# A change to a kernel

A Trainium2 kernel in raw Bass for eight cores. Each change is traced through the code before it is run; then its result is given, and at the end why.

## The inputs

From the reference program:

~~~python
kernel_name = 'mk_macaron_d1_jaxref_r4_f9b17d'
~~~

The reference program's inputs, by name, type and shape, before any split over the cores:

~~~text
L0_attn_x: float32 [4, 512, 512]
L0_attn_Wq: float32 [2048, 512]
L0_attn_Wk: float32 [2048, 512]
L0_attn_Wv: float32 [2048, 512]
L0_attn_Wa: float32 [2048, 512]
L0_attn_ba: float32 [2048]
L0_attn_Wb: float32 [16, 512]
L0_attn_bb: float32 [16]
L0_attn_qconv_w: float32 [2048, 4]
L0_attn_qconv_b: float32 [2048]
L0_attn_kconv_w: float32 [2048, 4]
L0_attn_kconv_b: float32 [2048]
L0_attn_vconv_w: float32 [2048, 4]
L0_attn_vconv_b: float32 [2048]
L0_attn_Wg: float32 [2048, 512]
L0_attn_Wo: float32 [512, 2048]
L0_attn_ln_w: float32 [128]
L0_attn_ln_b: float32 [128]
L0_ffn_lut: float32 [16]
L0_ffn_gate_idx: int32 [1376, 512]
L0_ffn_up_idx: int32 [1376, 512]
L0_ffn_down_idx: int32 [512, 1376]
~~~

## The kernel

This version passes the check below. Parts that the changes do not touch are left out, as marked.

~~~python
from contextlib import ExitStack
import concourse.bass as bass
from concourse import mybir
F32 = mybir.dt.float32
F32R = mybir.dt.float32r
BF16 = mybir.dt.bfloat16
I32 = mybir.dt.int32
U8 = mybir.dt.uint8
U16 = mybir.dt.uint16
ALU = mybir.AluOpType
ACT = mybir.ActivationFunctionType
CORES = 8
P = 128
B, T, HID = 4, 512, 512
H, D, K = 16, 128, 4
N = H
INTER, LUT = 1376, 16
KH = HID // P
# ... lines 19 to 22 left out
TL = T * B // CORES
TO = TL // P
SUP, BLK = 32, 8
NB = SUP // BLK
NSUP = T // SUP
# ... lines 28 to 30 left out
GU_AT = [2 * KH * P * o for o in range(OT)]
GU = sum(2 * KH * rows(o) for o in range(OT))
WD = OT * HID
def mid(ap, axis, n):
# ... lines 35 to 37 left out
    return a.broadcast_to(shape)
def after(eng, sem, n):
    if n > 0:
        eng.wait_ge(sem, n)
class Space:
    def __init__(self, nc, ctx, tag):
        self.nc, self.ctx, self.tag = nc, ctx, tag
    def sb(self, name, shape, dt=F32):
        return self.ctx.enter_context(self.nc.sbuf_tensor(f"{self.tag}_{name}", shape, dt))
# ... lines 47 to 51 left out
    def sems(self, name, n):
        return [self.sem(f"{name}{j}") for j in range(n)]
# ... lines 54 to 58 left out
def row_stats(dve, x, n, st, mv, ve, stats):
# ... lines 60 to 65 left out
    dve.tensor_scalar(ve[:, :], mv[:, :, 1], EPS, None, ALU.add).then_inc(stats, 1)
def row_norm(dve, x, n, mv, rstd, xn, xn_done):
    for t in range(n):
        dve.tensor_scalar(xn[:, t, :], x[:, t, :], mv[:, t, 0:1], rstd[:, t:t + 1], ALU.subtract, ALU.mult)\
# ... lines 70 to 74 left out
def quantised_ffn(nc, xt, ident, x, lut, idx_d, gu_d, wd_d, W, w, w_in):
    with ExitStack() as ctx:
        s_ = Space(nc, ctx, "f1")
# ... lines 78 to 102 left out
        idx_in = s_.sems("idx_in", 2)
# ... lines 104 to 114 left out
        stored = s_.sems("stored", 2)
# ... lines 116 to 148 left out
        def _(sp):
# ... lines 150 to 153 left out
            sp.dma_start(lut_sb[:, :], lut.rearrange("(o k) -> o k", o=1).broadcast_to([P, LUT])).then_inc(lut_in, 16)
# ... lines 155 to 157 left out
            for p in range(1, PIECES + 1):
# ... lines 159 to 164 left out
                if p == 1:
                    for h in range(2):
                        sp.dma_start(w[h][:, :, :, :], W[h]).then_inc(w_in[h], 16)
# ... lines 168 to 207 left out
        def _(act):
            def shifted(out, src, scale, by):
                b = SHIFTS.index(by)
                return act.activation(out, src, ACT.Identity, bias=shift[:, b:b + 1], scale=scale)
# ... lines 212 to 259 left out
        def _(dve):
# ... lines 261 to 286 left out
            def hidden(o):
# ... lines 288 to 290 left out
                dve.tensor_tensor(hT[0:m, o, :], sil[0:m, :], pu[0:m, :], ALU.mult).then_inc(h_done, 1)
# ... lines 292 to 312 left out
            for t in range(TT):
                dve.wait_ge(o_done, TT * (WP - 1) + t + 1)
                dve.scalar_tensor_tensor(xt[:, t, :], po[t][:, :], 0.5, xt[:, t, :], ALU.mult, ALU.add).then_inc(y_done, 1)
MATS = "kvqag"
BACK = K // 2 * 2
def projections(nc, xt, ident, w, w_in, x1, live, k_d, v_d, a_d, q_d, g_d, b_d, W, cw_d, ba, Wb, bb):
    with ExitStack() as ctx:
        s_ = Space(nc, ctx, "pr")
# ... lines 321 to 345 left out
        out = s_.sems("out", 2)
# ... lines 347 to 353 left out
        UNITS = [(h, m) for h in range(H) for m in MATS]
        NCONV, NSIG = 3, 2
        def cols(m):
# ... lines 357 to 363 left out
        def conv_of(n):
            yt = y[conv_no(n) % RY]
            src = yt[:, BACK:BACK + TL] if UNITS[n][1] == "q" else yt[:, :]
            return src.rearrange("p (c t) -> p c t", t=SUP)
        block = ctx.enter_context(nc.Block())
        @block.sync
        def _(sp):
            sp.dma_start(wb[:, :, :], Wb.rearrange("(k p) h -> p k h", p=P)).then_inc(par_in, 16)
            sp.dma_start(bbc[:, :], bb.rearrange("(h o) -> h o", o=1)).then_inc(par_in, 16)
            sp.dma_start(liv[:, :], live.rearrange("(o t) -> o t", o=1).broadcast_to([H, T])).then_inc(par_in, 16)
# ... lines 374 to 380 left out
            for i in range(H // HC):
                hs = slice(i * HC, (i + 1) * HC)
# ... lines 383 to 406 left out
        def _(pe):
# ... lines 408 to 420 left out
            for n, (h, m) in enumerate(UNITS):
# ... lines 422 to 428 left out
                lo, hi = cols(m)
                i = MATS.index(m)
                passes = [(p[h % 2][:, i, k, :], q[:, k, lo:hi]) for k in range(KH) for p, q in ((wl, xh), (wh, xl), (wh, xh))]
                for j, (p, q) in enumerate(passes):
                    last = pe.matmul(pp[n % RP][:, 0:hi - lo], p, q, start=(j == 0), stop=(j == len(passes) - 1))
                last.then_inc(proj_done, 1)
        @block.scalar
        def _(act):
            def load_w(h):
                after(act, wl_done, M * (h - 1))
                act.dma_start(w[h % 2][:, :, :, :], W[h]).then_inc(w_in[h % 2], 16)
# ... lines 440 to 456 left out
            for n, (h, m) in enumerate(UNITS):
# ... lines 458 to 460 left out
                lo, hi = cols(m)
                p = pp[n % RP][:, 0:hi - lo]
                if m in "kvq":
                    i = MATS.index(m)
                    after(act, silu_done, conv_no(n) - RY + 1)
                    act.activation(y[conv_no(n) % RY][:, 0:hi - lo], p, ACT.Identity,
# ... lines 467 to 481 left out
        def _(dve):
# ... lines 483 to 491 left out
            dve.tensor_tensor(be[:, 0, :], be[:, 1, :], liv[:, :], ALU.mult).then_inc(b_done, 1)
            dve.wait_ge(b_done, 1)
            dve.tensor_scalar(be[:, 1, :], be[:, 0, :], -1.0 / D, None, ALU.mult).then_inc(b_done, 1)
            def silu(n):
                dve.wait_ge(gate_done, conv_no(n) + 1)
                r = res_of(*UNITS[n])
                dve.tensor_tensor(r, r, conv_of(n), ALU.mult).then_inc(silu_done, 1)
            for n, (h, m) in enumerate(UNITS):
                if m not in "kvq":
                    if m == "a":
                        silu(n - 1)
                    continue
                i, lo, hi = MATS.index(m), *cols(m)
                wdt = hi - lo
                c = conv_no(n)
                yt, p = y[c % RY], pp[n % RP]
                dve.wait_ge(conv_open, c + 1)
                for j in range(1, K):
                    if j > 1:
                        dve.wait_ge(taps, (K - 2) * c + j - 1)
                    ins = dve.scalar_tensor_tensor(yt[:, j:wdt], p[:, 0:wdt - j], cw[:, h, i, K - 1 - j:K - j], yt[:, j:wdt],
                                                   ALU.mult, ALU.add)
                    ins.then_inc(taps if j < K - 1 else conv_done, 1)
                if m != MATS[0]:
                    silu(n - 1)
def scan(nc, k_d, v_d, a_d, q_d, b_d, o, al_d):
    with ExitStack() as ctx:
        s_ = Space(nc, ctx, "sc")
        GR = 2
        HG = N // GR
        HEADS = [slice(g * HG, (g + 1) * HG) for g in range(GR)]
        TILE = P // SUP
        TG = HG // TILE
        CB = HG * BLK
        two = lambda name, shape: [s_.sb(f"{name}{u}", shape) for u in range(2)]
        k, v, a = (two(x, [P, N, SUP]) for x in "kva")
        b = two("b", [P, 2, N, SUP])
        kbq = two("kbq", [P, 2, N, SUP])
        r = two("r", [P, N, SUP])
        Dp = two("Dp", [P, NB, N, BLK + 1, BLK + 1])
        suf = two("suf", [P, NB + 1, N])
        KROW = [N * sum(BLK - 1 - i for i in range(s)) for s in range(BLK)]
        QROW = [N * sum(BLK - i for i in range(s)) for s in range(BLK + 1)]
        KP, QP = KROW[BLK - 1], QROW[BLK]
        kk = s_.sb("kk", [P, NB, KP])
        G = two("G", [P, NB, KP])
# ... lines 538 to 544 stand in the diff
        wS = two("wS", [CB, D])
        wF = two("wF", [P, TG, D])
        X = [s_.sb(f"X{g}", [CB, NB - 1, 2, HG * (SUP - BLK)]) for g in range(GR)]
        kx = s_.sb("kx", [P, NB, N, BLK])
        XF = [s_.sb(f"XF{g}", [P, TG, 2, TILE * SUP]) for g in range(GR)]
        kS = two("kS", [P, GR * TG, D])
        S = two("S", [P, HG, D])
        aT = s_.sb("aT", [N, D])
        Ab = s_.sb("Ab", [P, N, D])
        ident = s_.sb("ident", [P, P])
        ones = s_.sb("ones", [P, P])
        busy = s_.sb("busy", [P, 512], BF16)
        mask = s_.sb("mask", [CB, HG])
        mask_t = s_.sb("mask_t", [P, TILE])
        pG = s_.ps("pG")
        pZ = s_.ps("pZ", GR)
        pC = s_.ps("pC", GR)
        pX = s_.ps("pX")
        pT = s_.ps("pT")
# ... lines 564 to 577 stand in the diff
        def is_q(c):
            return c >= QSUP
        def nq(c):
            return max(0, c - QSUP)
        def loads(c):
            return 16 * sum(5 if is_q(i) else 4 for i in range(c % 2, c + 1, 2))
        def blocks(ap):
            return ap.rearrange("p n (j t) -> p j n t", j=NB)
        CH = 2 * BLK
        CHAIN = NB * CH
        DP = BLK + NB
        XS = GR * (NB - 1)
        XALL = XS + GR
        ROWS = TILE
        WFS = 2
        LAST = NSUP - 1
        al_no = lambda c: GR + (2 * GR + 1) * c
        kt_no = lambda c, g: g if c == 0 else al_no(c - 1) + 1 + g
        wf_no = lambda c, g: al_no(c) + 1 + GR + g
        def x_no(c, p):
            return p if c == 0 else XS + XALL * (c - 1) + p + min(p // 2, GR)
        def xf_no(c, g):
            return x_no(c + 1, 2 * g + 1) + 1
        K_AT, Q_AT = {1: 0, 2: 1, 4: 2, 5: 3}, {0: 0, 1: 1, 2: 2, 3: 3, 4: 4}
        def grams(c, p):
            qs = [("q", c, Q_AT[p])] if p in Q_AT and is_q(c) else []
            ks = [("k", c + 1, K_AT[p])] if p in K_AT and c < LAST else []
            return qs + ks
        GRAMS = [("k", 0, j) for j in range(NB)] + [m for c in range(NSUP) for p in range(XALL if c < LAST else XS) for m in grams(c, p)]
        G_NO = {m: i for i, m in enumerate(GRAMS)}
        def gram_bank(m):
            kind, c, i = m
            if kind == "k":
                return kk[:, i, :], G[c % 2][:, i, :], pG[:, 0:KP]
            if i == 0:
                return kq[:, :, 0:QROW[1]], Gq[c % 2][:, :, 0:QROW[1]], pG[:, :].rearrange("p (j x) -> p j x", j=NB)
            return kq[:, i - 1, QROW[1]:], Gq[c % 2][:, i - 1, QROW[1]:], pG[:, 0:QP - QROW[1]]
        def pc(g, c, j):
# ... lines 616 to 621 stand in the diff
            return pZ[g][:, :].rearrange("p (i n t) -> p i n t", i=2, t=SUP)
        FILL_START, FILL_CROSS = 8, 3
        FILLS, FILLQ = (4, 4, 4, 4, 4, 4, 8, 12), (2, 1, 0, 0, 0, 0, 4, 7)
        UPDATES = ({7: ((0, 0), (0, 1)), 0: ((0, 2), (0, 3)), 1: ((1, 0), (1, 1)), 2: ((1, 2), (1, 3))},
                   {7: [(0, i) for i in range(TILE)], 1: [(1, i) for i in range(TILE)]})
        def updates(c, p):
            of = c if p >= XS else c - 1
            return [(of, i, r_) for i, r_ in UPDATES[is_q(of)].get(p, ()) if 0 <= of < LAST - 1]
        def keys(eng, c):
            u = c % 2
            eng.wait_ge(in_done[u], loads(c))
            if c >= 2:
                eng.wait_ge(x_mm, x_no(c - 2, XS - 1) + 1)
                if c >= 3:
                    eng.wait_ge(x_mm, xf_no(c - 3, GR - 1) + 1)
                for g in range(GR):
                    after(eng, z_mm[g], c - 2)
            eng.tensor_tensor(kbq[u][:, 0, :, :], k[u][:, :, :], b[u][:, 1, :, :], ALU.mult).then_inc(kb_done, 1)
            eng.wait_ge(kb_done, c + 1)
            if c:
                eng.wait_ge(G_mm, G_NO["k", c - 1, NB - 1] + 1)
            kv, kbv = blocks(k[u][:, :, :]), blocks(kbq[u][:, 0, :, :])
            for s in range(BLK - 1):
                m = BLK - 1 - s
                ins = eng.tensor_tensor(kk[:, :, KROW[s]:KROW[s + 1]].rearrange("p j (n t) -> p j n t", n=N),
                                         kbv[:, :, :, s + 1:], kv[:, :, :, s:s + 1].broadcast_to([P, NB, N, m]), ALU.mult)
            ins.then_inc(kk_done, 1)
        @block.sync
        def _(sp):
            def load(c):
                u = c % 2
                if c >= 2:
                    sp.wait_ge(kk_done, c - 1)
                    sp.wait_ge(dp_step, DP * (c - 1))
                    sp.wait_ge(r_done, c - 1)
                    sp.wait_ge(kx_done, c - 1)
                    sp.wait_ge(x_mm, xf_no(c - 2, GR - 1) + 1)
                    sp.wait_ge(t_mm, kt_no(c - 2, GR - 1) + 1)
                    if is_q(c - 2):
                        sp.wait_ge(kq_done, nq(c - 1))
                        for g in range(GR):
                            sp.wait_ge(z_mm[g], c - 1)
                for dst, src in ((k, k_d), (a, a_d), (v, v_d)):
                    sp.dma_start(dst[u][:, :, :], src[:, c]).then_inc(in_done[u], 16)
                sp.dma_start(b[u][:, :, :, :], b_d[c:c + 1].broadcast_to([P, 2, N, SUP])).then_inc(in_done[u], 16)
                if is_q(c):
                    sp.dma_start(kbq[u][:, 1, :, :], q_d[:, c - QSUP]).then_inc(in_done[u], 16)
            load(0)
            for c in range(NSUP):
                if c < LAST:
                    load(c + 1)
                    sp.wait_ge(t_out, al_no(c) + 1)
                    sp.dma_start(al_d[c], aT[:, :]).then_inc(al_st, 16)
                    sp.wait_ge(al_st, 16 * (c + 1))
                    for g in range(GR):
                        after(sp, s_dec[g], c)
                    sp.dma_start(Ab[:, :, :], al_d[c:c + 1].broadcast_to([P, N, D])).then_inc(al_ld, 16)
        @block.gpsimd
        def _(pool):
            identity_step(pool, ident, consts)
            pool.memset(ones[:, :], 1.0).then_inc(consts, 1)
            pool.memset(mask[:, :], 1.0).then_inc(consts, 1)
            pool.wait_ge(consts, 4)
            pool.affine_select(out=mask[:, :], in_=mask[:, :], compare_op=ALU.is_ge, fill=0.0, base=0,
                               pattern=[[-BLK, HG]], channel_multiplier=1).then_inc(consts, 1)
            pool.wait_ge(consts, 5)
            pool.affine_select(out=mask[:, :], in_=mask[:, :], compare_op=ALU.is_ge, fill=0.0, base=BLK - 1,
                               pattern=[[BLK, HG]], channel_multiplier=-1).then_inc(consts, 1)
            pool.memset(mask_t[:, :], 1.0).then_inc(consts, 1)
            pool.wait_ge(consts, 7)
            pool.affine_select(out=mask_t[:, :], in_=mask_t[:, :], compare_op=ALU.is_ge, fill=0.0, base=0,
                               pattern=[[-SUP, TILE]], channel_multiplier=1).then_inc(consts, 1)
            pool.wait_ge(consts, 8)
            pool.affine_select(out=mask_t[:, :], in_=mask_t[:, :], compare_op=ALU.is_ge, fill=0.0, base=SUP - 1,
                               pattern=[[SUP, TILE]], channel_multiplier=-1).then_inc(consts, 1)
            pool.wait_ge(consts, CONSTS)
            pool.wait_ge(cleared, CLEARED)
            def decays(c):
                u = c % 2
                if c >= 2:
                    for g in range(GR):
# ... lines 703 to 709 stand in the diff
                for s in range(BLK, 0, -1):
                    av = blocks(a[u][:, :, :])[:, :, :, s - 1:s]
                    after(pool, dp_step, n if s < BLK else 0)
                    pool.tensor_tensor(Dp[u][:, :, :, s - 1, s:], Dp[u][:, :, :, s, s:],
                                       av.broadcast_to([P, NB, N, BLK + 1 - s]), ALU.mult).then_inc(dp_step, 1)
                    n += 1
                pool.tensor_tensor(r[u][:, :, :], v[u][:, :, :], b[u][:, 0, :, :], ALU.mult).then_inc(r_done, 1)
                for j in range(NB - 1, -1, -1):
                    pool.wait_ge(dp_step, n)
                    pool.tensor_tensor(suf[u][:, j, :], suf[u][:, j + 1, :], Dp[u][:, j, :, 0, BLK], ALU.mult).then_inc(dp_step, 1)
                    n += 1
            def queries(c):
                u = c % 2
                if nq(c):
                    pool.wait_ge(G_mm, G_NO["q", c - 1, NB] + 1)
                for s in range(BLK):
                    m = BLK - s
                    ins = pool.tensor_tensor(kq[:, :, QROW[s]:QROW[s + 1]].rearrange("p j (n t) -> p j n t", n=N),
                                             blocks(kbq[u][:, 1, :, :])[:, :, :, s:],
                                             blocks(k[u][:, :, :])[:, :, :, s:s + 1].broadcast_to([P, NB, N, m]), ALU.mult)
                ins.then_inc(kq_done, 1)
            def q_pairs(c):
                u = c % 2
                pool.wait_ge(G_out, G_NO["q", c, NB] + 1)
                for s in range(BLK):
                    f = Gq[u][:, :, QROW[s]:QROW[s + 1]].rearrange("p j (n t) -> p j n t", n=N)
                    pool.tensor_tensor(f, f, Dp[u][:, :, :, s + 1, s + 1:], ALU.mult).then_inc(dq_done, 1)
            def o_mult(c):
                u = c % 2
# ... lines 739 to 745 stand in the diff
                        ins = pool.tensor_tensor(f, f, e.broadcast_to([P, hi - lo, N, BLK - s]), ALU.mult)
                        if hi == NB:
                            ins.then_inc(om_done, 1)
            def state_decay(c, g):
                pool.wait_ge(al_ld, 16 * (c + 1))
                pool.wait_ge(z_mm[g], c + 1)
                after(pool, s_sum[g], ROWS * c)
                pool.tensor_tensor(S[g][:, :, :], S[g][:, :, :], Ab[:, HEADS[g], :], ALU.mult).then_inc(s_dec[g], 1)
            decays(0)
            pool.wait_ge(kk_done, 1)
            keys(pool, 1)
            for c in range(NSUP):
                if c and is_q(c - 1):
                    q_pairs(c - 1)
                    o_mult(c - 1)
                if c < LAST:
                    decays(c + 1)
                if c < LAST - 1:
                    state_decay(c, 0)
                if c < LAST and is_q(c + 1):
                    queries(c + 1)
                if c + 2 < NSUP:
                    keys(pool, c + 2)
                if c < LAST - 1:
                    state_decay(c, 1)
            q_pairs(LAST)
            o_mult(LAST)
        @block.tensor
        def _(pe):
            def gram(m):
                kind, c, i = m
                if i == 0:
                    pe.wait_ge(kk_done if kind == "k" else kq_done, c + 1 if kind == "k" else nq(c) + 1)
                src, _, bank = gram_bank(m)
                after(pe, G_out, G_NO[m])
                pe.matmul(bank, ones[:, :], src, start=True, stop=True).then_inc(G_mm, 1)
            def turn(no, srcs):
                after(pe, t_out, no)
                for i, src in enumerate(srcs):
                    rows_ = src.shape[1]
                    last = pe.transpose(pT[0:rows_, i * D:(i + 1) * D], src, ident[:, :])
# ... lines 787 to 789 left out
            def k_tiles(c, g):
                pe.wait_ge(in_done[c % 2], loads(c))
                turn(kt_no(c, g), tiles(k[c % 2], g * HG))
            def decay_rows(c):
                pe.wait_ge(dp_step, DP * (c + 1))
                turn(al_no(c), [suf[c % 2][:, 0, :]])
            def cross(c, j, g):
                u, rem = c % 2, SUP - (j + 1) * BLK
                if j == 0 and g == 0:
                    pe.wait_ge(kx_done, c + 1)
                    pe.wait_ge(kb_done, c + 1)
                    pe.wait_ge(in_done[u], loads(c))
                after(pe, x_out, x_no(c, GR * j + g))
                for i in range(1 + is_q(c)):
                    last = pe.matmul(pX[0:CB, i * HG * rem:(i + 1) * HG * rem], kx[:, j, HEADS[g], :].rearrange("p n t -> p (n t)"),
                                     kbq[u][:, i, HEADS[g], (j + 1) * BLK:], start=True, stop=True)
                last.then_inc(x_mm, 1)
            def cross_super(c, g):
                Q = 1 + is_q(c + 1)
                after(pe, x_out, xf_no(c, g))
                for t in range(TG):
                    hs = slice(g * HG + t * TILE, g * HG + (t + 1) * TILE)
                    for i in range(Q):
                        at = (t * Q + i) * P
                        last = pe.matmul(pX[:, at:at + P], k[c % 2][:, hs, :].rearrange("p n t -> p (n t)"),
                                         kbq[(c + 1) % 2][:, i, hs, :], start=True, stop=True)
                last.then_inc(x_mm, 1)
            def z_start(c, g):
                u = c % 2
                pe.wait_ge(kb_done, c + 1)
                pe.wait_ge(in_done[u], loads(c))
                after(pe, s_sum[1], ROWS * (c - 2) + ROWS)
                if c >= 2:
                    pe.wait_ge(zf[g], NB * (c - 1))
                for n in range(HG):
                    last = pe.matmul(zbank(g)[:, 0:1 + is_q(c), n, :], S[g][:, n, :],
                                     kbq[u][:, 0:1 + is_q(c), g * HG + n, :], start=True, stop=True)
                last.then_inc(z_mm[g], 1)
# ... lines 828 to 834 stand in the diff
                w = (1 + is_q(c)) * HG * (SUP - (j + 1) * BLK)
                pe.matmul(pC[g][:, 0:w], wS[g][:, :], X[g][:, j, :, :].rearrange("p i x -> p (i x)")[:, 0:w],
                          start=True, stop=True).then_inc(c_mm[g], 1)
            def correct_super(c, g):
# ... lines 839 to 845 stand in the diff
                    last = pe.matmul(pc(g, c, NB - 1)[:, :, t * TILE:(t + 1) * TILE, :], wF[g][:, t, :], XF[g][:, t, 0:Q, :],
                                     start=True, stop=True)
                last.then_inc(c_mm[g], 1)
            def update(c, g, i):
                if g == 0 and i < 2:
                    pe.wait_ge(zf[i], NB * (c + 1))
                elif i < 2:
                    pe.wait_ge(s_sum[0], ROWS * c + i + 3)
                else:
                    pe.wait_ge(s_sum[g], ROWS * c + i - 1)
                at = slice(SUP * i, SUP * (i + 1))
                pe.wait_ge(s_dec[g], c + 1)
                pe.matmul(u_bank(i), ident[:, :], S[g][:, i::TILE, :], start=True, stop=False)
                for t in range(TG):
                    last = pe.matmul(u_bank(i)[:, t * D:(t + 1) * D], kS[c % 2][at, g * TG + t, :], wF[g][at, t, :],
                                     start=False, stop=(t == TG - 1))
                last.then_inc(u_mm[g], 1)
            def stay_busy(n):
                for _ in range(n):
                    pe.matmul(pW[:, :], busy[:, 0:P], busy[:, :], start=True, stop=True)
            pe.wait_ge(consts, CONSTS)
            pe.wait_ge(cleared, CLEARED)
            stay_busy(FILL_START)
            for g in range(GR):
                k_tiles(0, g)
            for m in GRAMS[0:NB]:
                gram(m)
            for p in range(XS):
                cross(0, p // GR, p % GR)
                stay_busy(FILL_CROSS)
            for c in range(NSUP):
                more = c < LAST
                for p in range(XALL if more else XS):
                    j, g = p // GR, p % GR
                    first, others = grams(c, p)[:1], grams(c, p)[1:]
                    if j < NB - 1:
                        correct(c, g, j)
# ... lines 883 to 886 left out
                    if j < NB - 1 and more:
# ... lines 888 to 890 left out
                    if p == 0 and more:
# ... lines 892 to 894 left out
                    if more and p in (3, 5):
                        z_start(c + 1, p // 4)
                    if more and p in (4, 5):
                        k_tiles(c + 1, p - 4)
                    if more and p in (1, 3):
                        cross_super(c, p // 2)
                    stay_busy((FILLQ if is_q(c) else FILLS)[p])
        @block.scalar
        def _(act):
            def copy_G(m):
                kind, c, i = m
                _, dst, src = gram_bank(m)
                act.wait_ge(G_mm, G_NO[m] + 1)
                for g in range(GR):
                    if kind == "k":
                        after(act, chain[g], CHAIN * (c - 1))
                if kind == "q":
                    after(act, o_step, BLK * (nq(c) - 1))
                act.activation(dst, src, ACT.Copy).then_inc(G_out, 1)
# ... lines 914 to 922 left out
            def order_k(c):
# ... lines 924 to 926 left out
                act.activation(kx[:, :, :, :], blocks(k[c % 2][:, :, :]), ACT.Copy).then_inc(kx_done, 1)
            def masked(dst, src, mask_, ins_of):
                for n in range(mask_.shape[1]):
                    ins = act.activation(dst[..., n, :], src[..., n, :], ACT.Copy, scale=mask_[:, n:n + 1])
                ins.then_inc(ins_of, 1)
            def x_mask(c, j, g):
                Q, rem = 1 + is_q(c), SUP - (j + 1) * BLK
                w = Q * HG * rem
                act.wait_ge(x_mm, x_no(c, GR * j + g) + 1)
                after(act, c_mm[g], NB * (c - 1) + j + 1)
                split = lambda ap: ap.rearrange("p (i n t) -> p i n t", i=Q, n=HG)
                masked(split(X[g][:, j, :, :].rearrange("p i x -> p (i x)")[:, 0:w]), split(pX[0:CB, 0:w]), mask, x_out)
            def xf_mask(c, g):
                Q = 1 + is_q(c + 1)
                act.wait_ge(x_mm, xf_no(c, g) + 1)
                after(act, c_mm[g], NB * c)
                masked(XF[g][:, :, 0:Q, :].rearrange("p t i (n s) -> p t i n s", n=TILE),
                       pX[:, 0:TG * Q * P].rearrange("p (t i n s) -> p t i n s", t=TG, i=Q, n=TILE), mask_t, x_out)
# ... lines 945 to 947 left out
            act.wait_ge(consts, CONSTS)
            act.wait_ge(cleared, CLEARED)
            order_k(0)
            for g in range(GR):
# ... lines 952 to 954 left out
            for p in range(XS):
                x_mask(0, p // GR, p % GR)
            for c in range(NSUP):
                more = c < LAST
                if more:
                    order_k(c + 1)
                for p in range(XALL if more else XS):
                    j, g = p // GR, p % GR
                    if j < NB - 1:
                        act.wait_ge(w_mm[g], (NB - 1) * c + j + 1)
                        after(act, c_mm[g], NB * c + j)
                        act.activation(wS[g][:, :], pC[g][0:CB, 0:D], ACT.Copy).then_inc(w_out[g], 1)
                    else:
                        after(act, u_mm[g], ROWS * c)
                        turn(wf_no(c, g), wF[g][:, :, :].rearrange("p t d -> p (t d)"))
                    for m in grams(c, p)[:1]:
                        copy_G(m)
                    if j < NB - 1 and more:
                        x_mask(c + 1, j, g)
                    for m in grams(c, p)[1:]:
                        copy_G(m)
                    if p == 0 and more:
                        copy_decays(c)
                    for u in updates(c, p):
                        copy_state(*u)
                    if more and p in (4, 5):
                        copy_k(c + 1, p - 4)
                    if more and p in (1, 3):
                        xf_mask(c, p // 2)
        @block.vector
        def _(dve):
            def k_pairs(c, s):
                u, m = c % 2, BLK - 1 - s
                if s == 0:
                    dve.wait_ge(dp_step, DP * (c + 1))
                    dve.wait_ge(G_out, G_NO["k", c, NB - 1] + 1)
                f = G[u][:, :, KROW[s]:KROW[s + 1]].rearrange("p j (n t) -> p j n t", n=N)
                dve.tensor_tensor(f, f, Dp[u][:, :, :, s + 1, s + 1:BLK], ALU.mult).then_inc(dg_done, 1)
            def at(c, j):
# ... lines 994 to 1075 stand in the diff
                dve.memset(suf[u][:, :, :], 1.0).then_inc(cleared, 1)
                dve.memset(S[u][:, :, :], 0.0).then_inc(cleared, 1)
            dve.wait_ge(cleared, CLEARED)
            keys(dve, 0)
            for s in range(BLK - 1):
                k_pairs(0, s)
            LEAD = 4
            def spare(c):
                w = {}
# ... lines 1085 to 1095 stand in the diff
                    put(c > 0 and is_q(c - 1), (1 + i // 4, "second", 1 + i % 4), o_add, c - 1, i)
                return w
            for c in range(NSUP):
                more = c < LAST
                work = spare(c)
                def between(*key):
                    for fn, args in work.get(key, ()):
                        fn(*args)
                for j in range(NB):
                    begin(c, 0, j)
                    for s in range(LEAD):
                        mult(c, 0, j, s)
                        between(j, "first", 2 * s)
                        add(c, 0, j, s)
                        between(j, "first", 2 * s + 1)
                    if j < NB - 1:
                        carry(c, 0, j)
                    begin(c, 1, j)
                    between(j, "both", 0)
                    for s in range(LEAD, BLK - 1):
                        mult(c, 0, j, s)
                        mult(c, 1, j, s - LEAD)
# ... lines 1118 to 1125 stand in the diff
                    for s in range(LEAD, BLK - 1):
                        mult(c, 1, j, s)
# ... lines 1128 to 1135 stand in the diff
def out_ffn(nc, o, g_d, x1, out, Wo, lnw_d, lnb_d, gu_d, wd_d):
    with ExitStack() as ctx:
        s_ = Space(nc, ctx, "ou")
        C = TL // SUP
        wo = s_.sb("wo", [P, H, HID])
        gu = s_.sb("gu", [P, GU])
        wd = s_.sb("wd", [P, OT, HID])
        g = s_.sb("g", [P, C, N, SUP])
        og = s_.sb("og", [P, N, TL])
        R = 2
        sq = [s_.sb(f"sq{j}", [P, N, SUP]) for j in range(R)]
        COLS = N * SUP // P
        ve = s_.sb("ve", [P, C * COLS])
        rs = s_.sb("rs", [P, C * COLS])
        lnw = s_.sb("lnw", [P, 1])
        lnb = s_.sb("lnb", [P, 1])
        x = s_.sb("x", [P, TO, HID])
        xn = s_.sb("xn", [P, TO, HID])
        xnT = s_.sb("xnT", [P, KH, TL])
        hT = s_.sb("hT", [P, OT, TL])
        sil = [s_.sb(f"sil{j}", [P, TL]) for j in range(2)]
        st = s_.sb("st", [P, TO, 6])
        mv = s_.sb("mv", [P, TO, 2])
        va = s_.sb("va", [P, TO])
        half = s_.sb("half", [P, 1])
        rstd = s_.sb("rstd", [P, TO])
        ident = s_.sb("ident", [P, P])
        avg = s_.sb("avg", [P, P])
        busy = s_.sb("busy", [P, 512], BF16)
        FILL0, FILL1, FILL2 = 4, 1, 14
        pm = s_.ps("pm", 2)
        pv = s_.ps("pv", 2)
        pr = s_.ps("pr")
        po = s_.ps("po", 2)
        pt = s_.ps("pt")
        sem = s_.sem
        ln_in = sem("ln_in")
        g_in, w_in, gu_in, wd_in, x_in = (sem(n) for n in ("g_in", "w_in", "gu_in", "wd_in", "x_in"))
# ... lines 1174 to 1195 left out
        def _(pool):
# ... lines 1197 to 1201 left out
            for i in range(2):
                pool.wait_ge(e_done, i + 1)
                h = slice(i * C // 2 * COLS, (i + 1) * C // 2 * COLS)
                pool.tensor_tensor(rs[:, h], ve[:, h], half[:, :].broadcast_to([P, C // 2 * COLS]), ALU.pow).then_inc(r_done, 1)
# ... lines 1206 to 1209 left out
        def _(pe):
# ... lines 1211 to 1216 left out
            def var(c):
                pe.wait_ge(sq_done, c + 1)
                for i in range(COLS):
                    at = c * COLS + i
                    last = pe.matmul(pr[:, at:at + 1], flat(sq[c % R][:, :, :])[:, i * P:(i + 1) * P], avg[:, 0:1],
                                     start=True, stop=True)
                last.then_inc(v_done, 1)
            def spread(c):
                pe.wait_ge(r_done, 1 + c // (C // 2))
                after(pe, n_done, c - 1)
                for i in range(COLS):
                    at = c * COLS + i
                    last = pe.matmul(pv[c % 2][:, i * P:(i + 1) * P], rs[:, at:at + 1].broadcast_to([P, P]), ident[:, :],
# ... lines 1230 to 1258 left out
            for a in range(OT):
                m = rows(a)
                after(pe, h_done, a - 1)
                for mat, (bank, s) in enumerate(((pm, gate_done), (pv, up_done))):
                    for k in range(KH):
                        at = GU_AT[a] + (mat * KH + k) * m
                        last = pe.matmul(bank[a % 2][0:m, 0:TL], gu[:, at:at + m], xnT[:, k, :], start=(k == 0), stop=(k == KH - 1))
# ... lines 1266 to 1296 left out
        def _(dve):
# ... lines 1298 to 1301 left out
            def scale(c):
                dve.wait_ge(rb_done, c + 1)
                oc = flat(o[:, c, :, :])
                dve.tensor_tensor(oc, oc, pv[c % 2][:, :], ALU.mult).then_inc(n_done, 1)
            def gate(c):
                dve.wait_ge(a_done, c + 1)
                dve.tensor_tensor(og[:, :, c * SUP:(c + 1) * SUP], o[:, c, :, :], g[:, c, :, :], ALU.mult).then_inc(og_done, 1)
            for c in range(C):
                centre(c)
                if c % (C // 2) == C // 2 - 1:
                    dve.wait_ge(v_done, c + 1)
                    h = slice((c + 1 - C // 2) * COLS, (c + 1) * COLS)
                    dve.tensor_scalar(ve[:, h], pr[:, h], EPS * D, None, ALU.add).then_inc(e_done, 1)
# ... lines 1315 to 1321 left out
            for t in range(TO):
                dve.wait_ge(p_done, t + 1)
                dve.tensor_tensor(x[:, t, :], x[:, t, :], po[t][:, :], ALU.add).then_inc(x2_done, 1)
# ... lines 1325 to 1329 left out
                dve.tensor_scalar(va[:, t:t + 1], mv[:, t, 1:2], EPS, None, ALU.add).then_inc(stats, 1)
                dve.wait_ge(rstd_done, t + 1)
                dve.tensor_scalar(xn[:, t, :], x[:, t, :], mv[:, t, 0:1], rstd[:, t:t + 1], ALU.subtract, ALU.mult)\
                   .then_inc(xn_done, 1)
            for a in range(OT):
# ... lines 1335 to 1337 left out
                dve.tensor_tensor(hT[0:m, a, :], sil[a % 2][0:m, :], pv[a % 2][0:m, 0:TL], ALU.mult).then_inc(h_done, 1)
            for t in range(TO):
                dve.wait_ge(o_done, t + 1)
                dve.scalar_tensor_tensor(x[:, t, :], po[t][:, :], 0.5, x[:, t, :], ALU.mult, ALU.add).then_inc(y_done, 1)
def program(nc, t):
# ... lines 1343 to 1348 left out
    with ExitStack() as ctx:
        s_ = Space(nc, ctx, "ab")
        xt, ident = s_.sb("xt", [P, TT, HID]), s_.sb("ident", [P, P])
        w, w_in = [s_.sb(f"w{j}", [P, len(MATS), KH, P]) for j in range(2)], s_.sems("w_in", 2)
        quantised_ffn(nc, xt, ident, t["x"], t["lut"], t["idx"], gu_d, wd_d, t["W"], w, w_in)
        projections(nc, xt, ident, w, w_in, x1, t["live"], k_d, v_d, a_d, q_d, g_d, b_d, t["W"], t["conv"], t["ba"], t["Wb"], t["bb"])
# ... lines 1355 to 1357 left out
def kernel(**inputs):
# ... lines 1359 to 1366 left out
    per_head = lambda W: W.reshape(H, D, KH, P).transpose(0, 3, 2, 1)
    conv = np.stack([np.concatenate([g[n + "conv_w"], g[n + "conv_b"][:, None]], axis=1).reshape(H, D, K + 1) for n in "kvq"], axis=2)
    shared = {
        "lut": g["lut"], "idx": np.concatenate(pieces, axis=1),
        "W": np.stack([per_head(g["W" + m]) for m in MATS], axis=2),
# ... lines 1372 to 1388 left out
~~~

## The check

Each version is built for the chip and then run in the instruction-level simulator with its race detector on. The run must end, and the outputs must be finite and agree with the reference within bounds. A version can fail by a data race, a semaphore race, a deadlock, NaN or inf, wrong values, a read of memory that it has not written, or a refusal by the build. The simulator fills memory that was never written with NaN and refuses most reads of bytes that still belong to an earlier tile.

## Change 1, to the kernel above

~~~diff
--- before.py
+++ after.py
@@ -538,7 +538,7 @@
         kq = s_.sb("kq", [P, NB, QP])
         Gq = two("Gq", [P, NB, QP])
         tmp = two("tmp", [P, HG, BLK])
-        z = two("z", [P, 2, HG, SUP])
+        z0 = s_.sb("z0", [P, HG, BLK])
         zt = two("zt", [P, 2, HG, SUP])
         W = two("W", [P, NB - 1, HG, BLK])
         WF = two("WF", [P, HG, SUP])
@@ -564,14 +564,15 @@
         pW = s_.ps("pW")
         sem, sems = s_.sem, s_.sems
         consts, cleared = sem("consts"), sem("cleared")
-        CONSTS, CLEARED = 9, 9
+        CONSTS, CLEARED = 9, 8
         in_done = sems("in_done", 2)
         kb_done, r_done, kk_done, dp_step, kq_done = (sem(x) for x in ("kb_done", "r_done", "kk_done", "dp_step", "kq_done"))
         G_mm, G_out, x_mm, x_out, kx_done = (sem(x) for x in ("G_mm", "G_out", "x_mm", "x_out", "kx_done"))
         t_mm, t_out, al_st, al_ld = (sem(x) for x in ("t_mm", "t_out", "al_st", "al_ld"))
         dg_done, dq_done = sem("dg_done"), sem("dq_done")
         z_mm, w_mm, w_out, c_mm, u_mm = (sems(x, GR) for x in ("z_mm", "w_mm", "w_out", "c_mm", "u_mm"))
-        chain, w_done, wf_done, zf, c_used = (sems(x, GR) for x in ("chain", "w_done", "wf_done", "zf", "c_used"))
+        chain, w_done, wf_done, zf, z_add = (sems(x, GR) for x in ("chain", "w_done", "wf_done", "zf", "z_add"))
+        r_out = sems("r_out", GR)
         s_dec, s_sum, os_done = (sems(x, GR) for x in ("s_dec", "s_sum", "os_done"))
         om_done, o_step = sem("om_done"), sem("o_step")
         block = ctx.enter_context(nc.Block())
@@ -616,6 +617,10 @@
             c, rem = (c, SUP - (j + 1) * BLK) if j < NB - 1 else (c + 1, SUP)
             w = (1 + is_q(c)) * HG * rem
             return pC[g][:, 0:w].rearrange("p (i n t) -> p i n t", i=1 + is_q(c), n=HG)
+        def incoming(g, c, j):
+            return pc(g, c, j - 1) if j else pc(g, c - 1, NB - 1)
+        def solved(g, c, j):
+            return incoming(g, c, j)[:, 0, :, 0:BLK]
         def u_bank(i):
             return pZ[i % 2][:, 0:TG * D]
         def zbank(g):
@@ -703,7 +708,7 @@
                         pool.wait_ge(wf_done[g], WFS * (c - 1))
                         pool.wait_ge(zf[g], NB * (c - 1))
                         if is_q(c - 2):
-                            pool.wait_ge(os_done[g], nq(c - 1))
+                            pool.wait_ge(os_done[g], NB * nq(c - 1))
                     pool.wait_ge(t_mm, al_no(c - 2) + 1)
                 pool.wait_ge(in_done[u], loads(c))
                 n = DP * c
@@ -739,7 +744,7 @@
                 pool.wait_ge(dq_done, BLK * nq(c + 1))
                 for lo, hi in ((0, NB),) if c < LAST else ((0, NB - 1), (NB - 1, NB)):
                     for g in range(GR):
-                        pool.wait_ge(chain[g], CHAIN * c + CH * hi)
+                        pool.wait_ge(r_out[g], NB * nq(c) + hi)
                     for s in range(BLK):
                         f = Gq[u][:, lo:hi, QROW[s]:QROW[s + 1]].rearrange("p j (n t) -> p j n t", n=N)
                         e = blocks(r[u][:, :, :])[:, lo:hi, :, s:s + 1]
@@ -828,7 +833,10 @@
             def correct(c, g, j):
                 n = NB * c + j
                 pe.wait_ge(w_done[g], (NB - 1) * c + j + 1)
-                after(pe, c_used[g], n)
+                pe.wait_ge(zf[g], n + 1)
+                if is_q(c):
+                    pe.wait_ge(os_done[g], NB * nq(c) + j + 1)
+                    pe.wait_ge(r_out[g], NB * nq(c) + j + 1)
                 pe.transpose(pC[g][0:CB, 0:D], W[g][:, j, :, :].rearrange("p n t -> p (n t)"), ident[:, :]).then_inc(w_mm[g], 1)
                 pe.wait_ge(x_out, x_no(c, GR * j + g) + 1)
                 pe.wait_ge(w_out[g], (NB - 1) * c + j + 1)
@@ -839,7 +847,9 @@
                 Q = 1 + is_q(c + 1)
                 pe.wait_ge(wf_done[g], WFS * (c + 1))
                 turn(wf_no(c, g), tiles(WF[g], 0))
-                after(pe, c_used[g], NB * c + NB - 1)
+                if is_q(c):
+                    pe.wait_ge(os_done[g], NB * nq(c + 1))
+                    pe.wait_ge(r_out[g], NB * nq(c + 1))
                 pe.wait_ge(x_out, xf_no(c, g) + 1)
                 pe.wait_ge(t_out, wf_no(c, g) + 1)
                 for t in range(TG):
@@ -994,82 +1004,83 @@
                 return CHAIN * c + CH * j
             def begin(c, g, j):
                 u, n, Q = c % 2, at(c, j), is_q(c)
-                cols = slice(j * BLK, (j + 1) * BLK)
-                rb = r[u][:, HEADS[g], cols]
+                rb, rp = r[u][:, HEADS[g], j * BLK:(j + 1) * BLK], solved(g, c, j)
                 if j == 0 and g == 0:
                     dve.wait_ge(r_done, c + 1)
+                src, zc = z0[:, :, :], incoming(g, c, j)
                 if c or j:
                     m = NB * c + j
-                    add = pc(g, c, j - 1) if j else pc(g, c - 1, NB - 1)
-                    zr = lambda ap: ap[:, 0:1 + Q, :, j * BLK:]
                     dve.wait_ge(c_mm[g], m)
                     dve.wait_ge(zf[g], m)
-                    dve.tensor_tensor(zr(z[g]), zr(zt[g]), add, ALU.add).then_inc(c_used[g], 1)
-                    dve.wait_ge(c_used[g], m)
-                src = z[g][:, 0, :, cols]
+                    dve.tensor_tensor(zc, zt[g][:, 0:1 + Q, :, j * BLK:], zc, ALU.add).then_inc(z_add[g], 1)
+                    dve.wait_ge(z_add[g], m)
+                    src = rp
                 after(dve, chain[g], n)
-                dve.tensor_tensor(tmp[g][:, :, :], src, Dp[u][:, j, HEADS[g], 0, 0:BLK], ALU.mult).then_inc(chain[g], 1)
+                dve.tensor_tensor(rp, src, Dp[u][:, j, HEADS[g], 0, 0:BLK], ALU.mult).then_inc(chain[g], 1)
                 dve.wait_ge(chain[g], n + 1)
-                dve.tensor_tensor(rb, rb, tmp[g][:, :, :], ALU.add).then_inc(chain[g], 1)
+                dve.tensor_tensor(rp, rb, rp, ALU.add).then_inc(chain[g], 1)
+                if Q:
+                    dve.tensor_tensor(o[:, nq(c), HEADS[g], j * BLK:(j + 1) * BLK], zc[:, 1, :, 0:BLK], Dp[u][:, j, HEADS[g], 0, 1:],
+                                      ALU.mult).then_inc(os_done[g], 1)
             def mult(c, g, j, s):
                 u, m, n = c % 2, BLK - 1 - s, at(c, j) + 2 + 2 * s
                 f = G[u][:, j, KROW[s] + g * HG * m:KROW[s] + (g + 1) * HG * m].rearrange("p (n t) -> p n t", n=HG)
                 if j == 0 and s == 0:
                     dve.wait_ge(dg_done, (BLK - 1) * (c + 1))
                 dve.wait_ge(chain[g], n)
-                dve.tensor_tensor(tmp[g][:, :, 0:m], f, r[u][:, HEADS[g], j * BLK + s:j * BLK + s + 1].broadcast_to([P, HG, m]),
+                dve.tensor_tensor(tmp[g][:, :, 0:m], f, solved(g, c, j)[:, :, s:s + 1].broadcast_to([P, HG, m]),
                                   ALU.mult).then_inc(chain[g], 1)
             def add(c, g, j, s):
-                u, m, n = c % 2, BLK - 1 - s, at(c, j) + 2 + 2 * s
-                rb = r[u][:, HEADS[g], j * BLK + s + 1:(j + 1) * BLK]
+                m, n = BLK - 1 - s, at(c, j) + 2 + 2 * s
+                rb = solved(g, c, j)[:, :, s + 1:]
                 dve.wait_ge(chain[g], n + 1)
-                dve.tensor_tensor(rb, rb, tmp[g][:, :, 0:m], ALU.add).then_inc(chain[g], 1)
+                dve.tensor_tensor(rb, tmp[g][:, :, 0:m], rb, ALU.add).then_inc(chain[g], 1)
             def finish(c, g, j):
                 u = c % 2
-                src, dec = r[u][:, HEADS[g], j * BLK:(j + 1) * BLK], Dp[u][:, j, HEADS[g], 1:, BLK]
+                src, dec = solved(g, c, j), Dp[u][:, j, HEADS[g], 1:, BLK]
                 dve.wait_ge(chain[g], at(c, j + 1))
+                if is_q(c):
+                    dve.tensor_copy(r[u][:, HEADS[g], j * BLK:(j + 1) * BLK], src).then_inc(r_out[g], 1)
+                if j == NB - 1 and c == LAST:
+                    return
                 if j < NB - 1:
                     after(dve, w_mm[g], (NB - 1) * (c - 1) + j + 1)
                     after(dve, wf_done[g], WFS * c)
-                    dve.tensor_tensor(W[g][:, j, :, :], src, dec, ALU.mult).then_inc(w_done[g], 1)
+                    dve.tensor_tensor(W[g][:, j, :, :], dec, src, ALU.mult).then_inc(w_done[g], 1)
                 else:
-                    dve.tensor_tensor(WF[g][:, :, j * BLK:], src, dec, ALU.mult).then_inc(wf_done[g], 1)
+                    dve.tensor_tensor(WF[g][:, :, j * BLK:], dec, src, ALU.mult).then_inc(wf_done[g], 1)
             def carry(c, g, j):
                 Q = is_q(c)
                 rem = SUP - (j + 1) * BLK
                 A = mid(mid(Dp[c % 2][:, j, HEADS[g], 0, BLK], 2, rem), 1, 1 + Q)
-                after(dve, c_used[g], NB * c + j)
-                dve.tensor_tensor(zt[g][:, 0:1 + Q, :, (j + 1) * BLK:], z[g][:, 0:1 + Q, :, (j + 1) * BLK:], A, ALU.mult)\
-                   .then_inc(zf[g], 1)
+                zn = zt[g][:, 0:1 + Q, :, (j + 1) * BLK:]
+                if c or j:
+                    dve.tensor_tensor(zn, A, incoming(g, c, j)[:, :, :, BLK:], ALU.mult).then_inc(zf[g], 1)
+                else:
+                    dve.memset(zn, 0.0).then_inc(zf[g], 1)
             def carry_super(c, g):
                 Q = is_q(c + 1)
                 A = mid(mid(suf[c % 2][:, 0, HEADS[g]], 2, SUP), 1, 1 + Q)
                 dve.wait_ge(z_mm[g], c + 1)
-                dve.wait_ge(c_used[g], NB * c + NB - 1)
+                dve.wait_ge(z_add[g], NB * c + NB - 1)
                 dve.tensor_tensor(zt[g][:, 0:1 + Q, :, :], zbank(g)[:, 0:1 + Q], A, ALU.mult).then_inc(zf[g], 1)
             def to_end(c, g):
                 dve.wait_ge(w_done[g], (NB - 1) * (c + 1))
                 after(dve, t_mm, wf_no(c - 1, g) + 1 if c else 0)
                 dst = WF[g][:, :, 0:SUP - BLK].rearrange("p n (j s) -> p j n s", s=BLK)
                 dve.tensor_tensor(dst, W[g][:, :, :, :], mid(suf[c % 2][:, 1:NB, HEADS[g]], 3, BLK), ALU.mult).then_inc(wf_done[g], 1)
-            def o_state(c, g):
-                u = c % 2
-                dve.wait_ge(c_used[g], NB * c + NB - 1)
-                dve.tensor_tensor(blocks(o[:, nq(c), HEADS[g], :]), blocks(z[g][:, 1, :, :]), Dp[u][:, :, HEADS[g], 0, 1:],
-                                  ALU.mult).then_inc(os_done[g], 1)
             def o_add(c, s):
                 u = c % 2
                 ov = blocks(o[:, nq(c), :, :])[:, :, :, s:]
                 if s == 0:
                     for g in range(GR):
-                        dve.wait_ge(os_done[g], nq(c + 1))
+                        dve.wait_ge(os_done[g], NB * nq(c + 1))
                 dve.wait_ge(om_done, BLK * nq(c) + s + 1)
                 after(dve, o_step, BLK * nq(c) + s)
                 dve.tensor_tensor(ov, ov, Gq[u][:, :, QROW[s]:QROW[s + 1]].rearrange("p j (n t) -> p j n t", n=N),
                                   ALU.add).then_inc(o_step, 1)
             dve.memset(busy[:, :], 1.0).then_inc(cleared, 1)
-            for g in range(GR):
-                dve.memset(z[g][:, :, :, :], 0.0).then_inc(cleared, 1)
+            dve.memset(z0[:, :, :], 0.0).then_inc(cleared, 1)
             for u in range(2):
                 diagonal = Dp[u][:, :, :, :, :].rearrange("p j n s t -> p (j n) (s t)")[:, :, ::BLK + 2]
                 dve.memset(diagonal, 1.0).then_inc(cleared, 1)
@@ -1085,11 +1096,10 @@
                 def put(cond, key, fn, *args):
                     if cond:
                         w.setdefault(key, []).append((fn, args))
-                Q, more = is_q(c), c < LAST
+                more = c < LAST
                 for g, phase in enumerate(("first", "second")):
                     put(more, (3, phase, 1), to_end, c, g)
                     put(more, (3, phase, 3), carry_super, c, g)
-                    put(Q, (3, phase, 4), o_state, c, g)
                 for i in range(BLK - 1):
                     put(more, (3, "second", 2 + min(i, 4)), k_pairs, c + 1, i)
                 for i in range(BLK):
@@ -1118,8 +1128,7 @@
                         add(c, 0, j, s)
                         add(c, 1, j, s - LEAD)
                     mult(c, 1, j, LEAD - 1)
-                    if j < NB - 1 or more:
-                        finish(c, 0, j)
+                    finish(c, 0, j)
                     add(c, 1, j, LEAD - 1)
                     if j < NB - 1:
                         carry(c, 1, j)
@@ -1128,8 +1137,7 @@
                         between(j, "second", 2 * (s - LEAD))
                         add(c, 1, j, s)
                         between(j, "second", 2 * (s - LEAD) + 1)
-                    if j < NB - 1 or more:
-                        finish(c, 1, j)
+                    finish(c, 1, j)
                     between(j, "second", 6)
             for s in range(BLK):
                 o_add(LAST, s)
~~~

### Trace

1. Hunks in order.
- `z` (two of [P,2,8,32]) becomes one `z0` [P,8,8].
- CLEARED goes 9 to 8. `c_used` becomes `z_add`, and `r_out` (2) is new.
- New helpers `incoming` and `solved` name views of PSUM `pC[g]`.
- Pool `decays` waits `os_done` at `NB*nq(c-1)`. `o_mult` waits `r_out` in place of `chain`.
- PE `correct` and `correct_super` drop `c_used`; `correct` waits on `zf`, `os_done`, `r_out`, and `correct_super` on `os_done`, `r_out`.
- DVE `begin`, `mult`, `add`, `finish`, `carry`, `carry_super` move the solve from SBUF `r`/`z` into `pC[g]`. `o_state` goes, and its work is done per block in `begin`.
- `z` memsets become one `z0` memset. `put` of `o_state` goes. `finish` becomes unconditional.

2. Clear count. `busy` 1, `z0` 1, and per u: diagonal, `suf`, `S`, so 6. The total is 8 = CLEARED. The old count was 1+2+6 = 9, which agrees. `z0` is written before `dve.wait_ge(cleared, CLEARED)`, hence before `begin(0,0,0)`. SBUF use shrinks by 4096-256 bytes per partition; the semaphore count grows by two in a scope of about fifty.

3. Shapes. HG=8, BLK=8, SUP=32, NB=4. `incoming(g,0,0)` = `pc(g,-1,3)`: c becomes 0, rem 32, Q=1 group, w=256 columns. `solved` is then [P,8,8] with head stride 32. For j=1, `pc(g,c,0)` has rem 24, and `zt[:, 0:1+Q, :, 8:]` has 24. For j=3, rem 8 on both sides. For a q superblock at j=0, `pc(g,c-1,3)` uses `is_q(c)`, w=512 columns, exactly one 2 KiB bank. In `carry`, `incoming(...)[:, :, :, BLK:]` has SUP-(j+1)*8 columns: 24, 16, 8 for j=0,1,2, equal to `zn`. `Dp[..., 0, 1:]` has 8 columns against `zc[:,1,:,0:BLK]`. All match.

4. Are there two PSUM inputs in one DVE instruction? The Trainium skill's PSUM page allows one tensor input from PSUM and says the second reads as zeros. Each pair: `zt`+`zc` (SBUF, PSUM); `rp`*`Dp`; `rb`+`rp` with `rb` in `r`; `zc`*`Dp`; `f`*`solved`; `tmp`+`rb` where `rb` is now PSUM; `dec`*`src`; `A`*`incoming`; `zbank`*`A`. Each has exactly one, outputs are fp32, and all start at partition 0. Pool `o_mult` still reads SBUF `r`, so GpSimd meets no PSUM.

5. First read of `pC`. At c=0, j=0 the `if c or j` branch is skipped and `src = z0`. The first instruction writes `rp` = z0*Dp, the next reads `rp` after `wait_ge(chain[g], n + 1)`. `mult` s=0 reads `solved` columns just written. `carry(0,g,0)` must not read `incoming` columns 8: here, since nobody wrote them; it takes the `memset(zn, 0.0)` branch, and that also gives the old value 0*A. No unwritten byte is read.

6. Chain arithmetic. `begin` adds 2, seven mult/add pairs add 14, CH=16. `mult` s waits n=at+2+2s, `add` waits one more. In-place read-after-write through PSUM is therefore always waited. `finish` waits `at(c, j + 1)`. `tmp[g]` is no longer written in `begin`; `mult` s=0 of the next block comes after its chain wait, so the previous `add` has finished reading it.

7. `z_add` values. The first increment is at `begin(0,g,1)`, m=1; after `begin(c,g,j)` it is 4c+j. For c=5, j=2: waits c_mm 22, zf 22, adds, waits z_add 22. `carry_super` waits 4c+3, which `begin(c,g,3)` supplies earlier on the same queue: `begin(c,1,3)` precedes the "second" slots. `carry` overwrites `zt` columns that the add read, and `begin` already waited for that add. `zf` after `carry(c,g,j)` is 4c+j+1, and `carry_super` makes 4c+4.

8. Does PE overwrite `pC[g]` while DVE still uses it? `correct` transposes into `pC[g][0:CB, 0:D]`, on top of solved columns. The readers:
- `W` multiply, covered by `w_done` (4-1)c+j+1.
- `carry`, covered by `zf` n+1 = 4c+j+1.
- The q product, covered by `os_done` 4nq+j+1.
- The copy to `r`, covered by `r_out` 4nq+j+1.
- The z add and chain accesses, each waited by DVE itself before the `W` multiply is issued.

At j=3, `correct_super` waits `wf_done` 2(c+1), which needs both `to_end` and `finish`; the copy and q product are waited at 4nq(c+1), right for a q superblock. No `zf` wait exists there, but no `carry` runs at j=3 and `carry_super` reads `pZ`. The bank is closed to PE until all readers finish.

9. Bank collisions. The PSUM page counts any two engines on one bank and quadrant, even disjoint columns. ACT reads `pC[g][0:CB, 0:D]` after `w_mm`, PE's matmul waits `w_out`, DVE returns only after `c_mm[g]` m. Between `finish(c,0,j)` and `begin(c,0,j+1)` DVE touches only `pC[1]`. `carry(c,0,j)` precedes `finish(c,0,j)`, and `carry(c,1,j)` precedes `finish(c,1,j)`. No engine pair overlaps.

10. Accumulate bits: both matmuls into `pC` have `start=True`, so DVE-written data is never accumulated onto by accident.

11. `r` reuse. DVE reads `r` in `begin` and, for q superblocks, writes it in `finish`. Pool `decays(c)` rewrites it after `wf_done` 2(c-1); the `begin` reads are chain-waited before that. The copy's increments were waited by `o_mult(c-2)`, which precedes `decays(c)` on Pool. Could non-q superblocks need solved values in `r`? The printed later reader is `o_mult`, q only. Closed by `if is_q(c)`.

12. `o_mult` counts: all of c=LAST in two pieces, hi=3 then 4, waits 4nq+3 and 4nq+4. `finish(LAST,g,3)` is now run, copies, then returns before `WF`. Supplied. `os_done` for `o_add` is NB*nq(c+1), four per superblock and group, matching `begin`. `Dp` reuse in `decays` waits `os_done` 4nq(c-1), all of c-2. Good.

13. Deadlock. `correct(c,g,j)` needs `begin`, `carry` and `finish` of (c,g,j), all issued on DVE before `begin(c,g,j+1)`, the consumer of its `c_mm`. At LAST, carry runs for j<3, so zf 4*15+j+1 arrives. For c=7 to 8, `begin(8,g,0)` waits c_mm 32 from `correct_super(7)`, whose `if is_q(c)` is not taken. QSUP's line is left out. Lines 883 to 894 are left out, and nothing printed suggests they name `c_used`.

14. Values: the formula per block is unchanged (z*Dp + r, then the triangular adds), and q state output uses block columns that are final once block j begins. Weighing: no fault was found. The riskiest new access is PE's transpose onto `pC[g]` while DVE's `carry` and the `r` copy read it, closed by `pe.wait_ge(zf[g], n + 1)` and `pe.wait_ge(r_out[g], NB * nq(c) + j + 1)`. The forecast is a pass.

Verdict before the run: it passes the check (chance of passing: 90 in 100).

### Result

The version failed with a data race.

~~~text
RaceCondition: Single-core race (core 0)
WRITE(ou_busy) without proper synchronization with prior op WRITE(sc_Ab) that updates sc_al_ld to 240, but this WRITE only waited on sc_al_ld >= 224. The prior op is SDMA packets on HWDGE queue of SP (qSPDynamicHW) engines 0,1,2,3,4,5,6,7,8,9,10,11,12,13,14,15 (#167 on engine 0).
Prior Instruction I-3970 :  SP DMACopy wait:S[sc_s_dec1]>=14 out=[dt.float32@sc_Ab_set:[[2048, 128], [1, 2048]]] in=[dt.float32@al_d_set+28672:[[0, 128], [1, 2048]]] queue=qSPDynamicHW mode=Copy oob_is_err=True cce_op=AluOpType.bypass single_packet=False ant_dge_precooked=True  update:S[sc_al_ld]+=16
Current Instruction I-16355 :  PL Memset out=[dt.bfloat16@ou_busy_set:[[512, 128], [1, 512]]] mode=Const constant=16256  update:S[ou_consts_done]++1
~~~

## Trying a fix

The message sets the Pool memset of `ou_busy` against SP's last `Ab` load. That load, at c=14, raises `al_ld` to 240, but `state_decay` runs only for c below `LAST - 1`, so its last wait is 16*14 = 224. Nobody reads or awaits the fifteenth load. Replacing `z` by `z0` frees 3840 bytes. Counted from the two scopes' common base, `sc_Ab` now starts near byte 163712 instead of 167552, while the `ou` tensors end near 164188. The old layout kept `Ab` above them; now `ou_busy` reaches into it. The repair here is to leave no load in flight when `scan` ends. Giving the load its consumer's bound removes it for every later user of the bytes; a closing wait would keep a dead transfer.

~~~diff
--- before.py
+++ after.py
@@ -679,7 +679,8 @@
                     sp.dma_start(al_d[c], aT[:, :]).then_inc(al_st, 16)
                     sp.wait_ge(al_st, 16 * (c + 1))
-                    for g in range(GR):
-                        after(sp, s_dec[g], c)
-                    sp.dma_start(Ab[:, :, :], al_d[c:c + 1].broadcast_to([P, N, D])).then_inc(al_ld, 16)
+                    if c < LAST - 1:
+                        for g in range(GR):
+                            after(sp, s_dec[g], c)
+                        sp.dma_start(Ab[:, :, :], al_d[c:c + 1].broadcast_to([P, N, D])).then_inc(al_ld, 16)
         @block.gpsimd
         def _(pool):
~~~

The last `Ab` load is now c=13, and `state_decay(13, g)` waits for its 224, so no write of `Ab` is left open. The `aT` store and its `al_st` wait at 240 stay, which matters because `aT` now also lies under the `ou` tensors. Sizes do not change. The risks are a left-out wait for `al_ld` at 240, which would deadlock, and a second overlap opened by the shifted layout. Both look small. Chance of passing: 88 in 100.

The patched version passed the check.

The run confirms that the patched version is free of the reported race; it was not run on a chip. The patch cures the fault and gives up no part of the change, only a load that no printed line uses. The store of `al_d[14]` remains, also unread in print. The byte sums take `OT`, whose line is left out, as 11 and ignore padding, so they are estimates.

## Why change 1 failed

The rule is that the write of a DMA issued by SP or ACT stays open until a wait shows it complete, and bytes that a later scope reuses need that wait first. It comes from the race detector's message; the Trainium skill's DMA page agrees that only the full completion count shows that the data has landed.

The unwaited load also stands in the first kernel. Placement alone protected it there: by the sums above, no tile of the `ou` scope reached `Ab`.

A chip also lacks the order. The load is issued a superblock before `scan` ends, and the tile named looks like matmul filler, so real damage is unclear.

The trace in hindsight. Step 2 fell short. Its "SBUF use shrinks by 4096-256 bytes per partition" is right as a count, but of the layout it asked only about space. It took for granted that the tiles after `z` could move without meeting anything new.

No step then asked which writes in flight outlive the `sc` scope. The printed code shows one: the SP loop of the failing version loads `Ab` fifteen times, under `if c < LAST:`, and Pool's `state_decay` consumes fourteen, under `if c < LAST - 1:`. The patched version gives both the same bound. Adding up the tile lists of `scan` and `out_ffn` would have shown the new overlap, with `OT` inferred from `INTER`.

Step 14's "no fault was found" followed from tracing the edited lines alone. The counts of steps 6 to 8 and 12 hold. Step 2's "about fifty" semaphores was not counted, and nothing turns on it.

To carry over. When a change adds, resizes or removes an SBUF tile in either of two scopes that reuse the same space, recompute which tiles overlap. Also check that every DMA that SP or ACT issues into or out of the earlier scope's overlapped tiles has a wait that shows it complete before a compute engine writes there in the later scope.
